# A change to a kernel

A Trainium2 kernel in raw Bass. Each change is traced through the code before it is run; then its result is given, and at the end why.

## The inputs

From the reference program:

~~~python
kernel_name = 'mk_seq_postln_d1_jaxref_r8_22b9d2'
_drawn_inputs = setup_inputs
def setup_inputs(seed: int=0):
    np.random.seed(seed)
    _w = jnp.asarray
    def _L0_attn_setup():
        import jax, jax.numpy as jnp
        import numpy as np
        B, S, E, H = (8, 128, 128, 16)
        EPS = 0.001
        key = jax.random.key(seed)
        ks = jax.random.split(key, 5)
        x = jax.random.normal(ks[0], (B, S, E), dtype=jnp.float32)
        Wq = jax.random.normal(ks[1], (E, E), dtype=jnp.float32) * 0.02
        Wk = jax.random.normal(ks[2], (E, E), dtype=jnp.float32) * 0.02
        Wv = jax.random.normal(ks[3], (E, E), dtype=jnp.float32) * 0.02
        rel_table = jax.random.normal(ks[4], (2 * S - 1, H), dtype=jnp.float32) * 0.02
        gamma = jnp.ones((E,), dtype=jnp.float32)
        beta = jnp.zeros((E,), dtype=jnp.float32)
        return {'x': x, 'Wq': Wq, 'Wk': Wk, 'Wv': Wv, 'rel_table': rel_table, 'gamma': gamma, 'beta': beta}
    _L0_attn_in = _L0_attn_setup()
    def _L0_ffn_setup():
        import jax, jax.numpy as jnp
        import numpy as np
        TOP_K = 4
        key = jax.random.key(seed)
        ks = jax.random.split(key, 5)
        B, T, D = (2, 128, 128)
        P, PD = (32, 32)
        return {'x': jax.random.normal(ks[0], (B, T, D), dtype=jnp.float32), 'hasher_w': jax.random.normal(ks[1], (PD, D), dtype=jnp.float32) * 0.03, 'keys': jax.random.normal(ks[2], (P, PD), dtype=jnp.float32) * 0.1, 'values_down': jax.random.normal(ks[3], (P, D, PD), dtype=jnp.float32) * 0.01, 'values_up': jax.random.normal(ks[4], (P, PD, D), dtype=jnp.float32) * 0.01, 'scale': jnp.full((1,), 0.1, dtype=jnp.float32)}
    _L0_ffn_in = _L0_ffn_setup()
    _d = {'L0_attn_x': _L0_attn_in['x'], 'L0_attn_Wq': _L0_attn_in['Wq'], 'L0_attn_Wk': _L0_attn_in['Wk'], 'L0_attn_Wv': _L0_attn_in['Wv'], 'L0_attn_rel_table': _L0_attn_in['rel_table'], 'L0_attn_gamma': _L0_attn_in['gamma'], 'L0_attn_beta': _L0_attn_in['beta'], 'L0_ffn_hasher_w': _L0_ffn_in['hasher_w'], 'L0_ffn_keys': _L0_ffn_in['keys'], 'L0_ffn_values_down': _L0_ffn_in['values_down'], 'L0_ffn_values_up': _L0_ffn_in['values_up'], 'L0_ffn_scale': _L0_ffn_in['scale']}
    _x0 = _d['L0_attn_x']
    _d['L0_attn_x'] = jax.random.normal(jax.random.fold_in(jax.random.key(seed), 1), (4, 512, 128), dtype=_x0.dtype)
    del _x0
    return _d
def setup_inputs(seed=0):
    import zlib
    import numpy as np
    out = dict(_drawn_inputs(seed))
    spreads = {'L0_attn_gamma': (1.0, 0.2), 'L0_attn_beta': (0.0, 0.1)}
    factors = {'L0_attn_Wq': 8.0,
     'L0_attn_Wk': 8.0,
     'L0_ffn_hasher_w': 42.005,
     'L0_ffn_keys': 41.407,
     'L0_ffn_values_down': 44.173,
     'L0_ffn_values_up': 40.714}
    for name, (base, spread) in spreads.items():
        noise = np.random.default_rng([zlib.crc32(name.encode()), seed]).standard_normal(out[name].shape)
        drawn = base * np.exp(spread * noise) if base else spread * noise
        out[name] = jnp.asarray(drawn.astype(out[name].dtype))
    for name, factor in factors.items():
        out[name] = (out[name] * factor).astype(out[name].dtype)
    return out
~~~

## The kernel

This version passes the check below. Parts that the changes do not touch are left out, as marked.

~~~python
import concourse.bass as bass
from concourse import mybir
from contextlib import ExitStack
def bass_postln_attention_product_key_ffn(nc, x, w_q, w_k, w_v, rel_table, gamma, beta,
                                          hasher_w, keys, values_down, values_up, ffn_scale, out):
    F32, BF16 = mybir.dt.float32, mybir.dt.bfloat16
    ALU, ACT, AX = mybir.AluOpType, mybir.ActivationFunctionType, mybir.AxisListType
    B, S, E = x.shape
    H = rel_table.shape[1]
    D = E // H
    P = 128
    C = S // P
# ... lines 13 to 15 left out
    NE, PD = keys.shape
    NJ = P // PD
    FJ = NE // NJ
# ... lines 19 to 23 left out
    SCORE_SCALE = float(E) ** -0.5
    LEAD = 7
    EARLY = (LEAD - 1) * C
    HPB = S // H
    LAST = rel_table.shape[0] - 1
    NWIN = S
    TILE = 32
    EPS_ATTENTION, EPS_LN = 1e-3, 1e-5
    FILLER, MARK = -3.0e38, 3.0e38
    def constant_from(h):
        return min(max(-(-(LAST - S + HPB + HPB * h) // HPB), 0), H)
    CG = sum(constant_from((g + 1) * J - 1) == 0 for g in range(G))
    assert B % 2 == 0 and CG == G - 2
    assert all(S - 1 - HPB * g * J + (C - 1) * P // H + HPB * constant_from((g + 1) * J - 1) < NWIN
               for g in range(CG, G)) and NWIN - P >= LAST and constant_from(H - 1) < H
    ctx = ExitStack()
    with ctx:
        def sb(name, shape, dt=F32):
            return ctx.enter_context(nc.sbuf_tensor(name, shape, dt))
# ... lines 43 to 46 left out
        ident, ident_bf = sb("ident", [P, P]), sb("ident_bf", [P, P], BF16)
        minus_half = sb("minus_half", [P, C])
        wq_sb, wk_sb, wv_sb = sb("wq_sb", [P, E]), sb("wk_sb", [P, E]), sb("wv_sb", [P, E])
        gamma_sb, beta_sb = sb("gamma_sb", [P, E]), sb("beta_sb", [P, E])
        hasher_sb, keys_sb, keys_t = sb("hasher_sb", [PD, E]), sb("keys_sb", [NE, PD]), sb("keys_t", [PD, NE])
        sim_w = sb("sim_w", [P, NE])
        down_sb = sb("down_sb", [P, NE, PD])
        up_sb = sb("up_sb", [P, FJ, E])
# ... lines 55 to 57 left out
        x_sb = sb("x_sb", [P, B, C, E])
        x_t = sb("x_t", [P, 2, S])
        parts = sb("parts", [P, B, 2, PARTS, S], BF16)
        resid = sb("resid", [P, 2, 2, S])
        v_all = sb("v_all", [P, C, H, B, D])
        v_cur = sb("v_cur", [P, C, H, TILE])
        q_stack, k_stack = sb("q_stack", [P, H, S], BF16), sb("k_stack", [P, H, S], BF16)
# ... lines 65 to 68 left out
        probs = sb("probs", [P, 2, J, S])
        o_sb = sb("o_sb", [P, S])
        rsum = sb("rsum", [P, C, J, 2])
        attn = sb("attn", [P, C, E])
        bias_t = sb("bias_t", [P, 2, S])
        bias_v = sb("bias_v", [P, C, H, B, D])
        z = sb("z", [P, C, E])
        stats, mv = sb("stats", [P, C, 6]), sb("mv", [P, C, 2])
# ... lines 77 to 83 stand in the diff
        wsum, winv = sb("wsum", [P, C]), sb("winv", [P, C])
        w_tok, w_res = sb("w_tok", [P, C, NE]), sb("w_res", [P, C, NE])
        w_parts, w_t = sb("w_parts", [P, C, PARTS, NE], BF16), sb("w_t", [PARTS * NE, S], BF16)
        spread = sb("spread", [PARTS * NE, FJ, NJ, PD], BF16)
        w_rows = sb("w_rows", [P, FJ, S])
        tanh_sb = sb("tanh_sb", [P, 3, S])
        hid = sb("hid", [P, FJ, S])
        y, y_out = sb("y", [P, C, E]), sb("y_out", [P, C, E])
        st_ps = pb("st_ps", [P, 3, S])
        sm_ps = pb("sm_ps", [P, 2, S])
        ov_ps = pb("ov_ps", [P, S])
        mi_ps = pb("mi_ps", [P, S])
        si_ps = pb("si_ps", [P, S])
        stack_dram = nc.dram_tensor("stack_dram", [B, 2, H, D * PARTS * PARTS, S], BF16, kind="Internal").ap()
# ... lines 98 to 119 left out
        misc_ready, misc_done, hidden_made = sem("misc_ready"), sem("misc_done"), sem("hidden_made")
        side_ready, side_done = sem("side_ready"), sem("side_done")
        dve_step, pool_step, act_step = sem("dve_step"), sem("pool_step"), sem("act_step")
        spread_made, w_split, w_chain = sem("spread_made"), sem("w_split"), sem("w_chain")
        tail_spread, tail_copied = sem("tail_spread"), sem("tail_copied")
        tail_made, late_step, late_pool = sem("tail_made"), sem("late_step"), sem("late_pool")
        tail_down, tail_normed = sem("tail_down"), sem("tail_normed")
        tail_up, tail_y, half_made = sem("tail_up"), sem("tail_y"), sem("half_made")
        weighed, tail_weighed = sem("weighed"), sem("tail_weighed")
        y_made, y_stored = sem("y_made"), sem("y_stored")
        def maxima_of(t, u, more):
# ... lines 131 to 147 stand in the diff
            return is_misc(n) and n[:4] != "down"
        def is_side(n):
            return n in SIDE
        FIRST, SECOND, EVERY, LAST_ONE, TAIL = ((True, False, True, False), (True, True, True, False), (True,) * 4,
                                                (True, True, False, True), (False, True, False, True))
        KINDS = [FIRST, SECOND] + [EVERY] * (B - 3) + [LAST_ONE, TAIL]
        def here(n, attention, experts, more, late):
            if n in SPREAD and not attention:
                return False
            return (late if n[:2] == "up" else attention if n in OWN else experts) and (more or n != "shift0")
        def jobs_at(kind, u):
            return (SHORT_JOBS if kind == SECOND else TAIL_JOBS if kind == TAIL else JOBS).get(u, ([], []))
        def jobs_of(kind):
            return [n for u in range(U) for half in jobs_at(kind, u) for n in half if here(n, *kind)]
        def job(t, name, counted):
            before = 0 if counted is is_side else 1
            before += sum(counted(n) for kind in KINDS[:t] for n in jobs_of(kind))
            if t == B + 1:
                return before + 1
            names = jobs_of(KINDS[t])
            return before + sum(counted(n) for n in names[:names.index(name) + 1])
        def shift_job(t, g, counted):
            if g:
                return job(t, f"shift{g}", counted)
            return 1 if is0(t) else job(t - 1, "shift0", counted)
        FIRST_HALF, SECOND_HALF = range(C // 2), range(C // 2, C)
# ... lines 174 to 176 left out
        def hidden_count(f, j):
            return f * FJ + (TAIL_DOWN.index(j) if f == B - 1 else j) + 1
# ... lines 179 to 182 left out
        def tail_y_bank(c, width=S // 2):
            first = c % 2 * P
            return (si_ps[:, first:first + width] if c < C // 2 else st_ps[:, 0, first:first + width])
        def tail_bank(j):
            return [ov_ps[:, :], mi_ps[:, :], sm_ps[:, 0, :], sm_ps[:, 1, :]][j % 4]
        def score_bank(k):
            return 1 if k == U * J - 1 else k % 3
        def scores_since(k):
            return next(n for n in range(1, 5) if score_bank((k - n) % (U * J)) == score_bank(k))
        DVE_STEPS = ["astats", "amv", "bstats", "bmv", "top", "taken", "marked", "wexp", "wsum", "winv", "w"]
        LATE_STEPS = ["cstats", "cmv"]
# ... lines 194 to 200 stand in the diff
        POOL_TAIL, LATE_POOL_TAIL = ["aeps", "apow", "beps", "bpow", "sdiff"], ["ceps", "cpow"]
        def pool_at(f, name):
            if name in LATE_POOL:
                if f < B - 2:
                    return f * len(LATE_POOL) + (LATE_POOL.index(name) + 1)
                return (B - 2) * len(LATE_POOL) + (f - (B - 2)) * len(LATE_POOL_TAIL) + (LATE_POOL_TAIL.index(name) + 1)
            return f * len(POOL_STEPS) + ((POOL_TAIL if f == B - 1 else POOL_STEPS).index(name) + 1)
        ACT_TAIL = ["tanh0", "sexp"] + [f"tanh{j}" for j in TAIL_DOWN[1:]]
        def act_at(f, name):
            return f * len(ACT_STEPS) + ((ACT_TAIL if f == B - 1 else ACT_STEPS).index(name) + 1)
        def prep_banks(b):
            return [(st_ps[:, 0, :], st_ps[:, 1, :], st_ps[:, 2, :]), (ov_ps[:, :], mi_ps[:, :], si_ps[:, :])][b % 2]
# ... lines 213 to 223 left out
        def half_of(rows, half):
            return rows[half * (S // 2):(half + 1) * (S // 2)].rearrange("(c p) e -> p c e", p=P)
        block = ctx.enter_context(nc.Block())
        @block.sync
        def _(sp):
# ... lines 229 to 236 left out
            def load_shift(t, g):
                sp.wait_ge(misc_done, shift_job(t, g, is_kept))
# ... lines 239 to 246 left out
            sp.dma_start(beta_sb[:], bass.AP(beta.tensor, 0, [[0, P], [1, E]])).then_inc(beta_loaded, 16)
# ... lines 248 to 272 left out
            sp.dma_start(gamma_sb[:], bass.AP(gamma.tensor, 0, [[0, P], [1, E]])).then_inc(rows_loaded, 16)
# ... lines 274 to 276 left out
            sp.dma_start(up_sb[:], values_up.rearrange("(j n) p d -> (n p) j d", j=FJ)).then_inc(experts_loaded, 16)
            def round_(t, attention, experts, more, late):
                if attention:
                    if not is0(t):
                        load_slice(t, G - 1)
                    load_shift(t, 1)
                    for b in [1] if t == 0 else range(2, B) if t == 1 else []:
                        sp.wait_ge(parts_written[b], 2 * PARTS * 16)
                    if more:
                        load_slice(t + 1, 0)
# ... lines 287 to 298 stand in the diff
                if attention and more:
                    load_slice(t + 1, 2)
                    load_shift(t + 1, 0)
            def store(f):
                sp.wait_ge(y_made, f + 1)
                apart(sp)
                sp.dma_start(out[f].rearrange("(c p) e -> p c e", p=P), y_out[:]).then_inc(y_stored, 16)
            rounds(sp, round_)
            store(B - 2)
# ... lines 308 to 312 left out
        def _(pool):
            def split_shift(t, g):
                n, m = t * G + g, neg_max[:, g % 2, :]
                pool.wait_ge(max_ready, n * (J * C) + J * C)
                if not (is0(t) and g == 0):
                    pool.wait_ge(misc_ready, shift_job(t, g - 1, is_misc) if g else shift_job(t - 1, G - 1, is_misc))
# ... lines 319 to 334 left out
            def norm(f, k, eps, dst, src, centre=True):
                made, done = (late_step, late_pool) if k == "c" else (dve_step, pool_step)
                m, v, scale = (late_mv, late_veps, late_rstd) if k == "c" else (mv, veps, rstd)
                pool.wait_ge(made, dve_at(f, k + "mv"))
                apart(pool)
                nc.gpsimd.tensor_scalar(v[:], m[:, :, 1], eps, None, ALU.add).then_inc(done, 1)
                if centre:
                    nc.gpsimd.tensor_tensor(dst, src, m[:, :, 0:1].to_broadcast([P, C, E]), ALU.subtract) \
                        .then_inc(done, 1)
                pool.wait_ge(done, pool_at(f, k + "eps"))
                nc.gpsimd.tensor_tensor(scale[:], v[:], minus_half[:], ALU.pow).then_inc(done, 1)
                if centre:
                    pool.wait_ge(done, pool_at(f, k + "pow"))
                    return nc.gpsimd.tensor_tensor(dst, dst, scale[:].unsqueeze(2).to_broadcast([P, C, E]), ALU.mult)
            def weigh(f, t, j):
                pool.wait_ge(hidden_made, hidden_count(f, j))
                if t < B:
                    pool.wait_ge(side_done, job(t, f"w{j}", is_side))
# ... lines 353 to 355 left out
            def split_weights(f):
                pool.wait_ge(dve_step, dve_at(f, "w"))
                if f:
                    pool.wait_ge(side_ready, job(f, "wt", is_side))
# ... lines 360 to 372 left out
            nc.gpsimd.memset(ident[:], 0.0).then_inc(consts_made, 1)
            pool.wait_ge(consts_made, 1)
            nc.gpsimd.affine_select(out=ident[:], in_=ident[:], compare_op=ALU.not_equal, fill=1.0, base=0,
# ... lines 376 to 382 left out
            nc.gpsimd.memset(sim[:, :, NE:], FILLER)
# ... lines 384 to 386 left out
            nc.gpsimd.tensor_copy(ident_bf[:], ident[:]).then_inc(consts_made, 1)
# ... lines 388 to 394 left out
            for b in range(B):
                pool.wait_ge(prep_mm, 4 * b + 1)
                nc.gpsimd.tensor_tensor(x_sb[:, b], x_sb[:, b], beta_sb[:].unsqueeze(1).to_broadcast([P, C, E]),
# ... lines 398 to 407 left out
            for i in range(PARTS):
                rows = slice(i * NE, (i + 1) * NE)
# ... lines 410 to 412 left out
                nc.gpsimd.tensor_copy(spread[rows], ident[rows, rows].rearrange("r (j n) -> r j n", j=FJ).unsqueeze(3)
                                      .to_broadcast([NE, FJ, NJ, PD])).then_inc(spread_made, 1)
            pool.wait_ge(spread_made, PARTS)
            def round_(t, attention, experts, more, late):
                f = t - 1
                if attention and not is0(t):
                    fetch_values(t, G - 1)
                if experts and attention:
                    pool.wait_ge(misc_done, job(t, f"o{PAIRS - 1}", is_kept))
                    nc.gpsimd.tensor_tensor(z[:].rearrange("p c (h d) -> p c h d", d=D),
                                            attn[:].rearrange("p c (h d) -> p c h d", d=D),
                                            bias_v[:, :, :, f, :], ALU.add).then_inc(pool_step, 1)
                if attention:
                    split_shift(t, 1)
                if experts:
                    norm(f, "a", EPS_ATTENTION, z[:], z[:]).then_inc(pool_step, 1)
                    pool.wait_ge(pool_step, pool_at(f, "ascale"))
                    nc.gpsimd.tensor_tensor(z[:], z[:], gamma_sb[:].unsqueeze(1).to_broadcast([P, C, E]),
# ... lines 431 to 443 stand in the diff
                    pool.wait_ge(dve_step, dve_at(f, "top"))
                    nc.gpsimd.tensor_tensor(sdiff[:], sim[:, :, 0:NE], top[:, :, 0:1].to_broadcast([P, C, NE]),
                                            ALU.subtract).then_inc(pool_step, 1)
                if attention:
                    if more:
                        fetch_values(t + 1, 1)
# ... lines 450 to 455 stand in the diff
                    if more:
                        fetch_values(t + 1, 2)
                        split_shift(t + 1, 0)
                    if experts:
                        for j in range(FJ // 2, FJ):
                            weigh(f, t, j)
            def late_norm(f):
                pool.wait_ge(y_stored, f * 16 + 1)
                norm(f, "c", EPS_LN, y_out[:], y[:]).then_inc(y_made, 1)
            rounds(pool, round_)
            f = B - 1
            norm(f, "a", EPS_ATTENTION, None, None, centre=False)
            norm(f, "b", EPS_LN, None, None, centre=False)
            norm(f - 1, "c", EPS_LN, None, None, centre=False)
            pool.wait_ge(dve_step, dve_at(f, "top"))
            nc.gpsimd.tensor_tensor(sdiff[:], sim[:, :, 0:NE], top[:, :, 0:1].to_broadcast([P, C, NE]),
                                    ALU.subtract).then_inc(pool_step, 1)
# ... lines 473 to 475 left out
            norm(f, "c", EPS_LN, None, None, centre=False)
            pool.wait_ge(late_pool, pool_at(f, "cpow"))
            pool.wait_ge(y_stored, f * 16 + 1)
            for c in SECOND_HALF:
# ... lines 480 to 483 left out
        def _(act):
            def copy(dst, src, scale=1.0):
                return nc.scalar.activation(dst, src, ACT.Copy, scale=scale)
            def middle_parts(b):
                for a in range(2):
                    act.wait_ge(*((last_resid, a + 1) if b == B - 1 else (resid_made, 2 * b + a + 1)))
                    copy(parts[:, b, a, 1, :], resid[:, b % 2, a]).then_inc(mid_made if b else first_mid, 1)
            for b in range(B):
                turned, q_made, k_made = prep_banks(b)
                act.wait_ge(prep_mm, 4 * b + 1)
                copy(x_t[:, b % 2, :], turned).then_inc(prep_copied, 1)
                if b >= 2:
                    middle_parts(b - 1)
                for a, made in enumerate((q_made, k_made)):
                    act.wait_ge(prep_mm, 4 * b + 2 + a)
                    copy(parts[:, b, a, 0, :], made).then_inc(prep_copied, 1)
                    if b == B - 1:
                        act.wait_ge(low_made, split_count(b - 2, a))
                        copy(resid[:, 1, a], made).then_inc(last_copied, 1)
# ... lines 503 to 505 left out
                copy(v_all[:, :, :, b, :].rearrange("p c h d -> p (c h) d"),
                     turned.rearrange("p (n d) -> p n d", d=D)).then_inc(prep_copied, 1)
            act.wait_ge(table_mm, 1)
            copy(rel_t[:], st_ps[:, 0, :]).then_inc(table_copied, 1)
            act.wait_ge(table_mm, 2)
            copy(keys_t[:], st_ps[0:PD, 1, 0:NE]).then_inc(table_copied, 1)
            act.wait_ge(table_mm, 3)
            copy(sim_w[:], st_ps[:, 2, 0:NE]).then_inc(table_copied, 1)
            middle_parts(B - 1)
            def bias_copy(g):
# ... lines 516 to 521 left out
                copy(turned[:, 0:n, :], made)
                copy(turned[:, n:, :], made[:, n - 1:n, :].to_broadcast([P, H - n, HPB])).then_inc(bias_copied, 1)
            def bias_keep(g):
                act.wait_ge(bias_turned, g - CG + 1)
                copy(bias_v[:, :, g * J:(g + 1) * J].rearrange("p c j b d -> p c (j b d)"),
                     bias_banks(g)[1].rearrange("p (c n) -> p c n", c=C)).then_inc(bias_kept, 1)
            def bias_spread():
                act.wait_ge(bias_mm, 1)
                n = CG * J * B * D
                copy(bias_v[:, :, 0:CG * J].rearrange("p c h b d -> p c (h b d)"),
                     st_ps[:, 2, 0:n].unsqueeze(1).to_broadcast([P, C, n])).then_inc(bias_kept, 1)
            def shift_copy(t, g):
                act.wait_ge(misc_ready, shift_job(t, g, is_misc))
                if not (is0(t) and g == 0):
                    act.wait_ge(shift_loaded[(g - 1) % G], 16 * (t if g == 0 else t + 1))
                copy(shift_rows[:, :], mi_bf[0:PARTS * J * C, 0:P]).then_inc(misc_done, 1)
            mi_bf, si_bf = mi_ps[:, :].bitcast(BF16), si_ps[:, :].bitcast(BF16)
# ... lines 539 to 547 left out
            copy(half_scale[:], scale_sb[:], 0.5).then_inc(table_copied, 1)
# ... lines 549 to 553 left out
                nc.scalar.activation(probs[:, u % 2, j, :], st_ps[:, score_bank(u * J + j), :], ACT.Exp,
                                     scale=SCORE_SCALE).then_inc(probs_ready, 1)
            def o_copy(t, n, in_round):
                act.wait_ge(pv_done, t * U + 2 * C * (n + 1))
                if not (is0(t) and n == 0):
                    name = f"o{(n - 1) % PAIRS}"
                    act.wait_ge(*((side_ready, job(in_round, name, is_side)) if is_side(name) else
                                  (misc_ready, job(in_round, name, is_misc))))
                copy(o_sb[:], ov_ps[:]).then_inc(o_copied, 1)
# ... lines 563 to 574 stand in the diff
                    copy(w_t[:], si_bf[0:PARTS * NE, 0:S]).then_inc(side_done, 1)
                elif name in SPREAD:
                    j = int(name[1:])
                    act.wait_ge(side_ready, job(t, name, is_side))
                    if t > 1:
                        act.wait_ge(weighed, hidden_count(f - 1, j))
                    copy(w_rows[:, j], si_ps[:]).then_inc(side_done, 1)
                else:
                    act.wait_ge(misc_ready, job(t, name, is_misc))
                    j = int(name[4:])
                    nc.scalar.activation(tanh_sb[:, j % 3, :], mi_ps[:], ACT.Tanh, scale=0.5).then_inc(act_step, 1)
            def round_(t, attention, experts, more, late):
                def copies(half):
                    for name in half:
                        if name.startswith("shift") and here(name, attention, experts, more, late):
                            shift_copy(*((t, int(name[5:])) if name != "shift0" else (t + 1, 0)))
                        elif name in ("x1t", "sim", "wt") + SPREAD or name.startswith("down"):
                            if here(name, attention, experts, more, late):
                                expert_copy(t, name)
                for u in range(U):
                    before, behind = jobs_at((attention, experts, more, late), u)
                    if attention:
# ... lines 597 to 600 left out
                    if u == 2 * C and attention:
                        o_copy(t, 0, t)
                    copies(before)
                    if u == 8 and experts:
                        act.wait_ge(pool_step, pool_at(t - 1, "sdiff"))
                        nc.scalar.activation(sexp[:], sdiff[:], ACT.Exp).then_inc(act_step, 1)
                    if attention:
# ... lines 608 to 614 left out
            act.wait_ge(side_ready, job(B - 1, "o0", is_side))
            copy(o_sb[:], ov_ps[:]).then_inc(o_copied, 1)
            expert_copy(B, "x1t")
            expert_copy(B, "sim")
            tail_gate(0)
            act.wait_ge(pool_step, pool_at(B - 1, "sdiff"))
            nc.scalar.activation(sexp[:], sdiff[:], ACT.Exp).then_inc(act_step, 1)
# ... lines 622 to 627 left out
            expert_copy(B, "wt")
            tail_gate(6)
            for n, j in enumerate(TAIL_POOL):
                act.wait_ge(tail_spread, j + 1)
                copy(w_rows[:, j], tail_bank(j)).then_inc(tail_copied, 1)
# ... lines 633 to 636 left out
        def _(dve):
# ... lines 638 to 662 left out
            def attend(t, n, in_round):
                name = f"o{n}"
                if is_side(name):
                    dve.wait_ge(side_ready, job(in_round, name, is_side))
                else:
                    dve.wait_ge(misc_ready, job(in_round, name, is_misc))
                bank, done = (si_ps, side_done) if is_side(name) else (mi_ps, misc_done)
                o = bank[:].rearrange("p (c j k w) -> p c j k w", c=C, j=J, k=2)
# ... lines 671 to 678 left out
            def add_bias(f, part):
                heads = slice(part.start // D, part.stop // D)
                dve.wait_ge(side_done if part.start == 0 else misc_done,
                            job(f, "o0", is_side) if part.start == 0 else job(f + 1, f"o{PAIRS - 1}", is_kept))
                nc.vector.tensor_tensor(z[:, :, part].rearrange("p c (h d) -> p c h d", d=D),
                                        attn[:, :, part].rearrange("p c (h d) -> p c h d", d=D),
                                        bias_v[:, :, heads, f, :], ALU.add).then_inc(tail_made, 1)
            def norm_buffers(k):
                return (late_stats, late_mv, late_step) if k == "c" else (stats, mv, dve_step)
# ... lines 688 to 704 left out
            def flat(a):
                return a[:].rearrange("p c n -> p (c n)")
            def hidden(t, j):
                dve.wait_ge(act_step, act_at(t - 1, f"tanh{j}"))
                nc.vector.scalar_tensor_tensor(out=hid[:, j], in0=tanh_sb[:, j % 3, :], scalar=1.0, in1=mi_ps[:],
                                               op0=ALU.add, op1=ALU.mult).then_inc(hidden_made, 1)
            def find_top(f):
                for c in range(C):
                    i = nc.vector.max(top[:, c, :], sim[:, c, 0:NE])
# ... lines 714 to 716 left out
            def mark(f, chunks):
                after(f, "taken")
                for c in chunks:
                    i = nc.vector.match_replace(marked[:, c, :], taken[:, c, :], sim[:, c, :], MARK)
                if c == C - 1:
                    step(i)
            def weights_of_marked(f):
                after(f, "marked")
                dve.wait_ge(act_step, act_at(f, "sexp"))
                step(nc.vector.scalar_tensor_tensor(out=wexp[:], in0=marked[:, :, 0:NE], scalar=MARK, in1=sexp[:],
# ... lines 727 to 729 left out
            def share(f):
# ... lines 731 to 733 left out
                step(nc.vector.scalar_tensor_tensor(out=w_tok[:], in0=wexp[:], scalar=half_scale[:, 0:1],
                                                    in1=winv[:].unsqueeze(2).to_broadcast([P, C, NE]),
                                                    op0=ALU.mult, op1=ALU.mult))
            def expert_steps(t, u, s, attention, late):
                f = t - 1
                at = (u, s)
                if at == (1, 0):
                    attend(f, PAIRS - 1, t)
                elif at == (1, 3):
                    dve.wait_ge(pool_step, pool_at(f, "bias"))
                    stats_of(f, "a", z, FIRST_HALF)
                elif at == (2, 0):
# ... lines 746 to 775 stand in the diff
                stats_of(f, "c", y, chunks)
            def round_(t, attention, experts, more, late):
                for u in range(U):
                    maxima = maxima_of(t, u, more) if attention else []
# ... lines 780 to 795 stand in the diff
            rounds(dve, round_)
            def weigh(j):
                dve.wait_ge(hidden_made, hidden_count(B - 1, j))
                dve.wait_ge(tail_spread, j + 1)
                nc.vector.tensor_tensor(hid[:, j], hid[:, j], tail_bank(j), ALU.mult).then_inc(tail_weighed, 1)
            def tail_hidden(j):
                dve.wait_ge(act_step, act_at(B - 1, f"tanh{j}"))
                nc.vector.scalar_tensor_tensor(out=hid[:, j], in0=tail_tanh(j), scalar=1.0, in1=tail_down_bank(j),
# ... lines 804 to 806 left out
            add_bias(f, slice(E // 2, E))
# ... lines 808 to 811 left out
            for c in range(C):
                i = nc.vector.scalar_tensor_tensor(out=z[:, c, :], in0=z[:, c, :], scalar=mv[:, c, 0:1], in1=gamma_sb[:],
# ... lines 814 to 816 left out
            dve.wait_ge(pool_step, pool_at(f, "apow"))
            for c in range(C):
                i = nc.vector.scalar_tensor_tensor(out=z[:, c, :], in0=z[:, c, :], scalar=rstd[:, c:c + 1],
                                                   in1=x_sb[:, f, c, :], op0=ALU.mult, op1=ALU.add)
            i.then_inc(tail_made, 1)
            dve.wait_ge(tail_made, 4)
            stats_of(f, "b", z)
            mv_of(f, "b")
            late_y(f - 1, B)
# ... lines 826 to 835 stand in the diff
            share(f)
            tail_hidden(0)
            tail_hidden(1)
            tail_hidden(2)
            tail_hidden(3)
            tail_hidden(7)
            tail_hidden(4)
            weigh(0)
# ... lines 844 to 850 left out
            dve.wait_ge(late_pool, pool_at(f - 1, "cpow"))
            dve.wait_ge(y_stored, (f - 1) * 16 + 1)
            for c in range(C):
                i = nc.vector.tensor_scalar(y_out[:, c, :], y[:, c, :], late_mv[:, c, 0:1], late_rstd[:, c:c + 1],
                                            ALU.subtract, ALU.mult)
            i.then_inc(y_made, 1)
            dve.wait_ge(y_made, B - 1)
            for half, chunks in enumerate((FIRST_HALF, SECOND_HALF)):
# ... lines 859 to 865 stand in the diff
                    i = nc.vector.bn_stats(late_stats[:, c, :], y[:, c, :])
                i.then_inc(tail_y, 1)
                dve.wait_ge(tail_y, 2 * half + 2)
                for c in chunks:
                    i = nc.vector.bn_aggr(late_mv[:, c, :], late_stats[:, c, :])
            i.then_inc(late_step, 2)
            dve.wait_ge(late_pool, pool_at(f, "cpow"))
            dve.wait_ge(y_stored, f * 16 + 1)
            for c in FIRST_HALF:
# ... lines 875 to 878 left out
        def _(pe):
            mi_bf, si_bf = mi_ps[:, :].bitcast(BF16), si_ps[:, :].bitcast(BF16)
            pitch = rel_t[:, :].ap[0][0]
            def prep(b):
# ... lines 883 to 889 left out
                for c in range(C):
                    i = nc.tensor.transpose(turned[:, c * P:(c + 1) * P], x_sb[:, b, c, :], ident[:])
# ... lines 892 to 942 left out
            def turn(dst, src, idn):
                return nc.tensor.transpose(dst, src, idn)
            def up(f, j, in_round):
                if j == 0:
                    count = job(in_round, f"up{FJ - 1}", is_side) - 1
                    if count > 0:
                        pe.wait_ge(side_done, count)
                pe.wait_ge(weighed, hidden_count(f, j))
                for c in range(C):
                    i = nc.tensor.matmul(si_ps[:, c * P:(c + 1) * P], hid[:, j, c * P:(c + 1) * P], up_sb[:, j, :],
                                         start=(j == 0 and c == 0), stop=(j == FJ - 1), skip_group_check=True)
                if j == FJ - 1:
                    i.then_inc(side_ready, 1)
            def tail_up_part(j, c):
                return nc.tensor.matmul(tail_y_bank(c, P), hid[:, j, c * P:(c + 1) * P], up_sb[:, j, :],
                                        start=(j == 0 and c % 2 == 0), stop=(j == FJ - 1), skip_group_check=True)
            def tail_up_ready(j):
                if j in TAIL_VECTOR:
                    pe.wait_ge(tail_weighed, TAIL_VECTOR.index(j) + 1)
                else:
                    pe.wait_ge(weighed, (B - 1) * FJ + TAIL_POOL.index(j) + 1)
# ... lines 964 to 967 left out
            def misc(t, name, kind):
                f = t - 1
                if name.startswith("up"):
                    up(t - 2, int(name[2:]), t)
                    return
                bank, ready = (si_ps, side_ready) if is_side(name) else (mi_ps, misc_ready)
                if is_side(name):
                    count = job(t, name, is_side) - 1
                    if count > 0:
                        pe.wait_ge(side_done, count)
                else:
                    count = job(t, name, is_kept)
                    pe.wait_ge(misc_done, count - 1 if is_kept(name) else count)
                    names = [n for n in jobs_of(kind) if is_misc(n)]
# ... lines 982 to 984 left out
                if name.startswith("o"):
                    n = int(name[1:])
                    pe.wait_ge(o_copied, (f if n == PAIRS - 1 else t) * PAIRS + n + 1)
                    for c in range(C):
                        i = turn(bank[:, c * P:(c + 1) * P], o_sb[:, c * P:(c + 1) * P], ident[:])
                elif name.startswith("shift"):
                    g = int(name[5:])
                    pe.wait_ge(shift_split, (t + 1 if g == 0 else t) * G + g + 1)
                    i = turn(mi_bf[:, 0:P], shift_parts[:].rearrange("p i n -> p (i n)"), ident_bf[:])
                elif name == "x1t":
                    if t < B:
                        pe.wait_ge(pool_step, pool_at(f, "bscale"))
# ... lines 997 to 1005 stand in the diff
                elif name == "wt":
                    pe.wait_ge(w_split, f + 1)
                    pe.wait_ge(spread_made, PARTS)
                    for c in range(C):
                        i = turn(si_bf[0:PARTS * NE, c * P:(c + 1) * P], w_parts[:, c].rearrange("p i n -> p (i n)"),
                                 ident_bf[:])
                elif name in SPREAD:
                    pe.wait_ge(side_done, job(t, "wt", is_side))
                    i = spread_weights(bank[:, :], int(name[1:]))
                else:
# ... lines 1016 to 1018 left out
                    i = nc.tensor.matmul(mi_ps[:], down_sb[:, j * NJ:(j + 1) * NJ, :], x1_t[:],
                                         start=True, stop=True)
                i.then_inc(ready, 1)
            def spread_weights(bank, j):
                return nc.tensor.matmul(bank, spread[:, j].rearrange("r n p -> r (n p)"), w_t[:], start=True, stop=True)
# ... lines 1024 to 1034 left out
            for n in range(NWIN // P):
                i = turn(st_ps[:, 0, n * P:(n + 1) * P], rel_win[:, n, :], ident[:])
# ... lines 1037 to 1039 left out
            turn(st_ps[0:PD, 1, 0:NE], keys_sb[:], ident[0:NE, 0:NE]).then_inc(table_mm, 1)
            early_maxima(1)
            pe.wait_ge(table_copied, 2)
            nc.tensor.matmul(st_ps[:, 2, 0:NE], hasher_sb[:], keys_t[:], start=True, stop=True).then_inc(table_mm, 1)
# ... lines 1044 to 1050 left out
            def bias_turn(g):
                pe.wait_ge(bias_copied, g - CG + 1)
                pe.wait_ge(bias_kept, g - CG + 1) if g == CG else pe.wait_ge(bias_copied, 2)
                for c in range(C):
                    i = turn(bias_banks(g)[1][:, c * P:(c + 1) * P], bias_t[:, g % 2, c * P:(c + 1) * P], ident[:])
                i.then_inc(bias_turned, 1)
            for g in range(CG, G):
# ... lines 1058 to 1060 left out
                for kc in range(C):
                    for j in range(J):
                        h = g * J + j
                        window = bass.AP(rel_t, S - 1 - HPB * h + (P // H) * kc, [[pitch, P], [HPB, n], [-1, HPB]])
# ... lines 1065 to 1069 left out
                if g == CG:
# ... lines 1071 to 1074 left out
                    turn(mi_bf[:, 0:P], shift_parts[:].rearrange("p i n -> p (i n)"), ident_bf[:]) \
                        .then_inc(misc_ready, 1)
# ... lines 1077 to 1082 left out
            def round_(t, attention, experts, more, late):
                kind = (attention, experts, more, late)
# ... lines 1085 to 1088 left out
                for u in range(U):
                    before, behind = jobs_at(kind, u)
                    todo = maxima_of(t, u, more) if attention else []
# ... lines 1092 to 1094 left out
                    def score(*heads):
                        for j in heads:
                            if attention:
                                scores(t, u, j)
                    spread = not any(here(n, *kind) and n[:2] in ("do", "up") for n in jobs_at(kind, u - 1)[1])
# ... lines 1100 to 1103 left out
                    if u and attention:
                        values(t, u - 1)
                    elif u == 0 and experts:
# ... lines 1107 to 1113 left out
            def keep_running(bank, n):
                for _ in range(n):
                    nc.tensor.matmul(bank, ident_bf[:], k_stack[:, 0, :], start=True, stop=True)
            def tail_spreading(j):
                spread_weights(tail_bank(j), j).then_inc(tail_spread, 1)
            def tail_first_layer(j):
                nc.tensor.matmul(tail_down_bank(j), down_sb[:, j * NJ:(j + 1) * NJ, :], x1_t[:],
# ... lines 1121 to 1123 left out
            pe.wait_ge(hidden_made, hidden_count(f - 1, FJ - 1))
            pe.wait_ge(o_copied, B * PAIRS)
            for c in range(C):
                i = turn(mi_ps[:, c * P:(c + 1) * P], o_sb[:, c * P:(c + 1) * P], ident[:])
            i.then_inc(misc_ready, 1)
            for j in range(FJ):
                up(f - 1, j, B)
            keep_running(st_ps[:, 0, :], 8)
            misc(B, "x1t", TAIL)
            keep_running(st_ps[:, 0, :], 3)
            misc(B, "sim", TAIL)
# ... lines 1135 to 1144 left out
            misc(B, "wt", TAIL)
            pe.wait_ge(hidden_made, hidden_count(f, 2))
            tail_first_layer(6)
            pe.wait_ge(side_done, job(B, "wt", is_side))
# ... lines 1149 to 1164 left out
            for j in range(FJ - CHUNKED, FJ):
                tail_up_ready(j)
            for chunks in (FIRST_HALF, SECOND_HALF):
                for j in range(FJ - CHUNKED, FJ):
# ... lines 1169 to 1188 left out
~~~

## The check

Each version is built for the chip and then run in the instruction-level simulator with its race detector on. The run must end, and the outputs must be finite and agree with the reference within bounds. A version can fail by a data race, a semaphore race, a deadlock, NaN or inf, wrong values, a read of memory that it has not written, or a refusal by the build. The simulator fills memory that was never written with NaN and refuses most reads of bytes that still belong to an earlier tile.

## Change 1, to the kernel above

~~~diff
--- before.py
+++ after.py
@@ -77,7 +77,7 @@
         late_stats, late_mv = sb("late_stats", [P, C, 6]), sb("late_mv", [P, C, 2])
         late_veps, late_rstd = sb("late_veps", [P, C]), sb("late_rstd", [P, C])
         veps, rstd = sb("veps", [P, C]), sb("rstd", [P, C])
-        x1, x1_t = sb("x1", [P, C, E]), sb("x1_t", [P, S])
+        x1, x1_t = sb("x1", [P, 2, C, E]), sb("x1_t", [P, S])
         sim, top, taken = sb("sim", [P, C, NE + 8 - TOPK]), sb("top", [P, C, 8]), sb("taken", [P, C, 8])
         sdiff, sexp = sb("sdiff", [P, C, NE]), sb("sexp", [P, C, NE])
         marked, wexp = sb("marked", [P, C, NE + 8 - TOPK]), sb("wexp", [P, C, NE])
@@ -131,17 +131,19 @@
             if t == 0 and u < C:
                 return [divmod(k, C) for k in range(EARLY + u * (C + 1), EARLY + (u + 1) * (C + 1))]
             return [(u + LEAD, c) for c in range(C) if more or u + LEAD < U]
-        JOBS = {0: (["up0", "up1"], ["o1"]), 1: (["up2", "up3"], []), 2: (["shift1", "up4"], ["up5"]),
-                3: (["up6"], ["up7"]), 4: ([], []), 5: ([], ["x1t"]),
-                6: (["shift2", "sim"], ["down0"]), 7: ([], ["down1"]), 8: ([], ["o0", "down2"]),
-                9: (["shift3"], ["down3"]), 10: ([], ["wt", "down4"]), 11: (["w0"], ["down5", "w1"]),
-                12: (["w2"], ["down6", "w3"]), 13: (["w4"], ["down7", "w5"]), 14: (["shift0", "w6"], []),
-                15: ([], ["w7"])}
-        SHORT_JOBS = {**JOBS, 5: ([], []), 6: (["x1t", "shift2"], ["sim", "down0"])}
+        JOBS = {0: (["up0"], ["o1"]), 1: (["up1"], []), 2: (["shift1"], ["up2"]), 3: (["up3"], []), 4: (["up4"], []),
+                5: (["up5"], ["x1t"]), 6: (["shift2", "up6"], ["sim"]), 7: (["up7"], ["down0"]), 8: ([], ["down1"]),
+                9: (["shift3"], ["down2"]), 10: (["o0"], ["down3"]), 11: (["wt"], ["down4"]), 12: (["w0"], ["down5", "w1"]),
+                13: (["w2"], ["down6", "w3"]), 14: (["shift0", "w4"], ["down7", "w5"]), 15: (["w6"], ["w7"])}
+        SHORT_JOBS = {**JOBS, 5: ([], []), 6: (["x1t", "shift2"], ["sim"])}
         TAIL_JOBS = {0: (["o1"], [f"up{j}" for j in range(FJ)]), 5: ([], ["x1t"]), 6: (["sim"], []), 11: ([], ["wt"])}
         OWN = ("shift0", "shift1", "shift2", "shift3", "o0")
         SPREAD = tuple(f"w{j}" for j in range(FJ))
-        SIDE = ("x1t", "sim", "o0", "wt", f"up{FJ - 1}") + SPREAD
+        SIDE = ("o0", "wt", f"up{FJ - 1}") + SPREAD
+        STATS_B, TOP, LATE_Y = (4, 0), (7, 1), (9, 2)
+        def after_at(at, n=1):
+            k = at[0] * C + at[1] + n
+            return k // C, k % C
         def is_misc(n):
             return n[:2] != "up" and n not in SIDE
         def is_kept(n):
@@ -194,7 +196,7 @@
         POOL_STEPS = ["bias", "aeps", "acentre", "apow", "ascale", "gamma", "resid", "beps", "bcentre", "bpow",
                       "bscale", "sdiff"]
         LATE_POOL = ["ceps", "ccentre", "cpow"]
-        ACT_STEPS = ["tanh0", "tanh1", "sexp"] + [f"tanh{j}" for j in range(2, FJ)]
+        ACT_STEPS = ["tanh0", "sexp"] + [f"tanh{j}" for j in range(1, FJ)]
         def dve_at(f, name):
             names = LATE_STEPS if name in LATE_STEPS else DVE_STEPS
             return f * len(names) + (names.index(name) + 1)
@@ -287,12 +289,12 @@
                     load_shift(t, 2)
                     if is0(t):
                         write_parts(2, slice(0, H), parts_written[2])
-                if late:
-                    store(t - 2)
                 if attention and more:
                     load_slice(t + 1, 1)
                 if attention:
                     load_shift(t, 3)
+                if late:
+                    store(t - 2)
                 if is0(t):
                     for b in range(3, B):
                         write_parts(b, slice(0, H), parts_written[b])
@@ -431,13 +433,9 @@
                                             ALU.mult).then_inc(pool_step, 1)
                     pool.wait_ge(pool_step, pool_at(f, "gamma"))
                     nc.gpsimd.tensor_tensor(z[:], z[:], x_sb[:, f], ALU.add).then_inc(pool_step, 1)
-                    if late:
-                        pool.wait_ge(side_done, job(t, f"up{FJ - 1}", is_side))
-                    norm(f, "b", EPS_LN, x1[:], z[:]).then_inc(pool_step, 1)
+                    norm(f, "b", EPS_LN, x1[:, f % 2], z[:]).then_inc(pool_step, 1)
                 if attention:
                     split_shift(t, 2)
-                    if late:
-                        late_norm(t - 2)
                     if more:
                         fetch_values(t + 1, 0)
                 if experts:
@@ -450,6 +448,8 @@
                     split_shift(t, 3)
                 if experts:
                     split_weights(f)
+                    if late:
+                        late_norm(t - 2)
                     for j in range(FJ // 2):
                         weigh(f, t, j)
                 if attention:
@@ -563,12 +563,12 @@
             def expert_copy(t, name):
                 f = t - 1
                 if name == "x1t":
-                    act.wait_ge(side_ready, job(t, name, is_side))
-                    copy(x1_t[:], si_ps[:]).then_inc(side_done, 1)
+                    act.wait_ge(misc_ready, job(t, name, is_misc))
+                    copy(x1_t[:], mi_ps[:]).then_inc(misc_done, 1)
                     return
                 if name == "sim":
-                    act.wait_ge(side_ready, job(t, name, is_side))
-                    copy(sim[:, :, 0:NE], si_ps[:, 0:C * NE].rearrange("p (c n) -> p c n", c=C)).then_inc(side_done, 1)
+                    act.wait_ge(misc_ready, job(t, name, is_misc))
+                    copy(sim[:, :, 0:NE], mi_ps[:, 0:C * NE].rearrange("p (c n) -> p c n", c=C)).then_inc(misc_done, 1)
                     return
                 if name == "wt":
                     act.wait_ge(side_ready, job(t, name, is_side))
@@ -746,30 +746,30 @@
                     stats_of(f, "a", z, SECOND_HALF)
                 elif at == (2, 1):
                     mv_of(f, "a")
-                elif at == ((3, 1) if late else (4, 2)):
+                elif at == (STATS_B if late else (4, 2)):
                     dve.wait_ge(pool_step, pool_at(f, "resid"))
                     stats_of(f, "b", z, FIRST_HALF)
-                elif at == ((3, 2) if late else (4, 3)):
+                elif at == (after_at(STATS_B) if late else (4, 3)):
                     stats_of(f, "b", z, SECOND_HALF)
-                elif at == ((3, 3) if late else (5, 0)):
+                elif at == (after_at(STATS_B, 2) if late else (5, 0)):
                     mv_of(f, "b")
-                elif at == ((6, 3) if late else (7, 0)):
-                    dve.wait_ge(side_done, job(t, "sim", is_side))
+                elif at == TOP:
+                    dve.wait_ge(misc_done, job(t, "sim", is_kept))
                     apart(dve)
                     find_top(f)
-                elif at == (7, 1):
+                elif at == after_at(TOP):
                     mark(f, FIRST_HALF)
-                elif at == (7, 2):
+                elif at == after_at(TOP, 2):
                     mark(f, SECOND_HALF)
-                elif at == (8, 2):
+                elif at == (8, 3):
                     weights_of_marked(f)
-                elif at == (8, 3):
+                elif at == (9, 1):
                     share(f)
-                if s == 0 and 7 <= u < 7 + FJ:
-                    hidden(t, u - 7)
+                if s == 0 and 8 <= u < 8 + FJ:
+                    hidden(t, u - 8)
             def late_y(f, in_round):
                 dve.wait_ge(side_ready, job(in_round, f"up{FJ - 1}", is_side))
-                nc.vector.scalar_tensor_tensor(out=flat(y), in0=flat(x1), scalar=2.0, in1=si_ps[:],
+                nc.vector.scalar_tensor_tensor(out=flat(y), in0=x1[:, f % 2].rearrange("p c e -> p (c e)"), scalar=2.0, in1=si_ps[:],
                                                op0=ALU.mult, op1=ALU.add).then_inc(side_done, 1)
             def late_stats_of(f, in_round, chunks=range(C)):
                 dve.wait_ge(side_done, job(in_round, f"up{FJ - 1}", is_side))
@@ -780,16 +780,18 @@
                     for s in range(C):
                         for pos_c in maxima[s:s + 1] if s < C - 1 else maxima[s:]:
                             maximum(t, *pos_c)
-                        if attention and (u, s) == (10, 1):
+                        if attention and (u, s) == (11, 1):
                             attend(t, 0, t)
                             if not more:
                                 add_bias(t, slice(0, E // 2))
                         if late and attention:
-                            if (u, s) == (4, 0):
+                            if (u, s) == LATE_Y:
                                 late_y(t - 2, t)
-                            elif (u, s) in ((4, 1), (4, 2)):
-                                late_stats_of(t - 2, t, FIRST_HALF if s == 1 else SECOND_HALF)
-                            elif (u, s) == (4, 3):
+                            elif (u, s) == after_at(LATE_Y):
+                                late_stats_of(t - 2, t, FIRST_HALF)
+                            elif (u, s) == after_at(LATE_Y, 2):
+                                late_stats_of(t - 2, t, SECOND_HALF)
+                            elif (u, s) == after_at(LATE_Y, 3):
                                 mv_of(t - 2, "c")
                         if experts:
                             expert_steps(t, u, s, attention, late)
@@ -826,10 +828,10 @@
             late_stats_of(f - 1, B)
             dve.wait_ge(pool_step, pool_at(f, "bpow"))
             for c in range(C):
-                nc.vector.tensor_scalar(x1[:, c, :], z[:, c, :], mv[:, c, 0:1], rstd[:, c:c + 1],
+                nc.vector.tensor_scalar(x1[:, f % 2, c, :], z[:, c, :], mv[:, c, 0:1], rstd[:, c:c + 1],
                                         ALU.subtract, ALU.mult).then_inc(tail_normed, 1)
             mv_of(f - 1, "c")
-            dve.wait_ge(side_done, job(B, "sim", is_side))
+            dve.wait_ge(misc_done, job(B, "sim", is_kept))
             find_top(f)
             mark(f, range(C))
             weights_of_marked(f)
@@ -859,7 +861,7 @@
                 dve.wait_ge(tail_up, half + 1)
                 part = slice(half * (C // 2), (half + 1) * (C // 2))
                 nc.vector.scalar_tensor_tensor(out=y[:, part].rearrange("p c e -> p (c e)"),
-                                               in0=x1[:, part].rearrange("p c e -> p (c e)"), scalar=2.0,
+                                               in0=x1[:, f % 2, part].rearrange("p c e -> p (c e)"), scalar=2.0,
                                                in1=tail_y_bank(part.start), op0=ALU.mult, op1=ALU.add).then_inc(tail_y, 1)
                 dve.wait_ge(tail_y, 2 * half + 1)
                 for c in chunks:
@@ -997,9 +999,9 @@
                     for c in range(C):
                         if t == B:
                             pe.wait_ge(tail_normed, c + 1)
-                        i = turn(bank[:, c * P:(c + 1) * P], x1[:, c, :], ident[:])
+                        i = turn(bank[:, c * P:(c + 1) * P], x1[:, f % 2, c, :], ident[:])
                 elif name == "sim":
-                    pe.wait_ge(side_done, job(t, "x1t", is_side))
+                    pe.wait_ge(misc_done, job(t, "x1t", is_kept))
                     for c in range(C):
                         i = nc.tensor.matmul(bank[:, c * NE:(c + 1) * NE], x1_t[:, c * P:(c + 1) * P], sim_w[:],
                                              start=True, stop=True)
~~~

### Trace

1. Hunks in order.
   - `x1` gains a slot axis: [P,2,C,E], 4 KiB per partition instead of 2.
   - The `JOBS` and `SHORT_JOBS` timetables are redrawn. `x1t` and `sim` leave `SIDE`, so they move from si_ps to mi_ps. `STATS_B`, `TOP`, `LATE_Y` and `after_at` are added.
   - `ACT_STEPS` puts `sexp` second.
   - SP: `store(t - 2)` moves behind `load_shift(t, 3)`.
   - Pool: the wait on side_done of up7 is removed, and `norm` b writes `x1[:, f % 2]`. `late_norm` moves behind `split_weights`.
   - ACT: the `x1t` and `sim` copies read mi_ps and use misc_ready and misc_done.
   - DVE: steps move; `hidden(t, u - 8)`; `late_y` at (9,2); `attend(t,0,t)` at (11,1). The tail uses the new slot and misc_done.
   - PE: x1 slot, and sim waits misc_done.

2. Numbers: B=4, C=4, FJ=8, NE=32, and G=J=4, U=16, PAIRS=2. `x1` in slot f%2 is 4×128 fp32, or 2 KiB. Growth is 2 KiB; some allocations are left out, so no total can be formed.

3. x1 and the removed wait. In round t Pool writes slot (t-1)%2 while `late_y(t-2)` reads slot t%2, so these are disjoint. The slot's last reader is `late_y(t-3)` at (9,2) of round t-1. `late_stats_of` then waits side_done for it, and DVE's bmv of round t comes later still. Pool's norm waits `dve_at(f,"bmv")`. In the tail f=3 writes slot 1 and `late_y(2,B)` reads slot 0. The last `late_y(1,3)` read of slot 1 lies in round 3 on the same DVE, with its completion already awaited. Every printed reader carries `f % 2`.

4. si_ps, rounds 2 and 3. The order is now up0..up7 (u 0 to 7), o0 (10 before), wt (11), w0..w7. up0 waits for all earlier side jobs, and nothing enters si_ps during the accumulation. o0 waits side_done through up7, which `late_y` increments at (9,2). That DVE step needs only work PE issues by u=9. This is ordered and not circular.

5. mi_ps. Round 2 order: o1, shift1, x1t, shift2, sim, down0, down1, shift3, down2..down6, shift0, down7. x1t waits `misc_done` for shift1; shift2 for x1t; sim for x1t and shift2; down0 for sim. ACT copies in the same order. In round 1, `SHORT_JOBS` gives shift1, x1t, shift2, sim (no o1 in it changes these waits), and the counts come from `jobs_of`, so they follow.

6. down7 now follows shift0. Can o1 of the next round overwrite mi_ps before `hidden(t,7)` at (15,0) reads it? Kept counts exclude down, and the wait in lines 982 to 984 is left out. Rounds 1 and 2 have maxima at every u, on the two sm_ps banks. Reuse at u=0 of the next round requires DVE maxima issued after (15,0), before the behind job o1, if the unseen maxima code waits per bank. For round 3 to the tail, PE prints `pe.wait_ge(hidden_made, hidden_count(f - 1, FJ - 1))`. The first case rests partly on unseen lines; nothing printed shows a gap.

7. hid reuse. `up7` reads hid in u=7, and `hidden(t,0)` writes at (8,0). It waits tanh0, which waits down0, behind up7 in PE order. The Trainium skill's TensorE page says matmuls complete in program order, so all eight reads end before the first write.

8. ACT order. tanh0 is behind u=7, sexp at u=8 before its behind jobs, tanh1 behind u=8. This is exactly `["tanh0","sexp","tanh1",...]`. The tail list already has tanh0, sexp.

9. DVE chain. sim is behind u=6; top at (7,1); marks at (7,2) and (7,3). Pool sdiff follows top, sexp comes at u=8, wexp at (8,3), and w at (9,1). The `DVE_STEPS` order is kept. b-stats in late rounds at (4,0),(4,1) and `mv_of` at (4,2) precede mv use. `hidden` ends at (15,0) with j=7, so all eight are issued.

10. wt before u=11 waits side_done of o0, made by `attend(t,0,t)` at (11,1). DVE first takes maxima 0 and 1 of u=11 (rounds 1 and 2). Does PE issue those before the `before` jobs? In the passing code, shift3 before u=9 reuses mi_ps after down2, whose `hidden` sits at (9,0) behind maximum 0 of u=9. So at least maximum 0 precedes the before jobs. sm_ps has two banks, which would let maximum 1 precede too. The loop lines are left out, so a cycle is possible but not shown. Round 3 has no maxima at u=11, so it cannot cycle.

11. Pool. `late_norm` waits cmv at (10,1), after `split_weights`, which needs w from (9,1). PE's wt needs w_split, and that comes before `late_norm`. `weigh` 0..3 need w3 (behind 13) and come before `split_shift(t+1,0)`, which PE wants before u=14. Forward only. SP's store waits y_made after load_shift 3, so shift3 is not held up. `y` is rewritten at (9,2) of the next round, after DVE waits on later Pool steps.

12. Tail. o1, x1t and sim share mi_ps: misc(B,"x1t") waits misc_done for o1, and sim waits for x1t. `tail_bank(1)` is mi_ps, but its spread follows wt, which needs DVE weights taken from the sim copy. `tail_down_bank` is left out. Were it to hand mi_ps to an early first layer, the sim copy could be overtaken. This is undecided. wt still waits side_done for `late_y(2,B)`.

13. Operands: ACT reading PSUM and writing SBUF, and fp32 matmul into mi_ps, are legal. sim writes 4×32 columns of one bank.

14. Weighing: no printed line shows a fault. The riskiest points are wt against `attend` at (11,1) and the tail's mi_ps use, both resting on unseen lines. The riskiest new access, Pool's early write of x1, is closed by `f % 2` and the bmv wait. The forecast is a pass, with deadlock the likeliest alternative.

Verdict before the run: it passes the check (chance of passing: 66 in 100).

### Result

The version passed the check.

## Why change 1 passed

A near version deadlocked:

~~~text
DeadlockException: Deadlock detected!
simulate(): machine quiescent with 11 timeline(s) still parked — deadlock:
  Core 0: DVE waits for ACT, ACT waits for PE, PE waits for DVE.
  Core 0: DVE is stuck at I-1907 (TensorScalarPtr, kernel.py:709): act_step (Sem161) is 0 and must be >= 1. ACT I-1038 (Activation, kernel.py:585) would add 1, but ACT is stuck at it; 35 more instructions would add to it.
  Core 0: ACT is stuck at I-1038 (Activation, kernel.py:585): misc_ready (Sem154) is 10 and must be >= 11. PE I-3324 (Matmult, kernel.py:1023) would add 1, but comes 2 instructions after I-3321, where PE is stuck; 41 more instructions would add to it.
[cut]
~~~

From that version to this one:

~~~diff
--- before.py
+++ after.py
@@ -768,6 +768,4 @@
                 if s == 0 and 8 <= u < 8 + FJ:
                     hidden(t, u - 8)
-                if s == 0 and 7 <= u < 7 + FJ:
-                    hidden(t, u - 7)
             def late_y(f, in_round):
                 dve.wait_ge(side_ready, job(in_round, f"up{FJ - 1}", is_side))
~~~

The redrawn `JOBS` puts `down0` behind u=7 and so on to `down7` behind u=14. Each `hidden` must therefore come one step later than before, which `if s == 0 and 8 <= u < 8 + FJ:` with `hidden(t, u - 8)` provides: `hidden` 0 at (8,0), `hidden` 7 at (15,0).

The near version also kept `hidden(t, u - 7)`, which put a first `hidden(t, 0)` at (7,0). DVE runs its program in order, so it parked there with `act_step` at 0, needing 1. That 1 is `tanh0`.

ACT was parked on `misc_ready` at 10, needing 11. Recounted from the code, 1 initial and 4 shift jobs of round 0 give 5. Then `o1`, `shift1`, `x1t`, `shift2`, `sim` give 10, and `down0` is 11.

PE was parked at I-3321, ahead of the `down0` matmul I-3324, waiting for DVE. Likely it wanted a score bank that a maximum of u=7 frees, behind the parked `hidden`; the message does not name that wait.

Without the extra lines DVE reaches those maxima, PE issues `down0`, and `hidden(t, 0)` follows at (8,0). The deciding rule comes from the code and the message: an in-order engine must not wait for a job whose issue needs its own later steps.

On a chip. No chip run of this version is shown, and a pass in the simulator leaves that open.

The trace in hindsight. The forecast was right. No single step decided it: step 7 (`tanh0` behind `down0`, `hidden` at (8,0)) and step 9 (`hidden` ends at (15,0)) came nearest, but neither tested whether `hidden` waits ahead of the maxima PE needs, the cycle the near version most likely hit (the message says that PE waits for DVE, but names no bank). Step 5 is false in "no o1 in it": `SHORT_JOBS` inherits entry 0 with `["o1"]` and round 1 has experts, so `o1` is job 6 of `misc_ready` and `down0` job 11.

Step 6 (mi_ps reuse by the next `o1`), step 10 (`wt` against `attend` at (11,1)) and step 12 (`tail_down_bank`) rested on left-out lines. The pass settles all three for the simulator: no race, no cycle.

To carry over. When a timetable of jobs on one engine is shifted, pair each producer's slot with its in-order consumer's slot, and check that the consumer does not park ahead of steps the producer's engine needs before it can issue the job.
